# A change to a kernel

A Trainium2 kernel in raw Bass. Each change is traced through the code before it is run; then its result is given, and at the end why.

## The inputs

From the reference program:

~~~python
kernel_name = 'mk_decoder_postln_d1_seqx_r4_b8bfa3'
~~~

The reference program's inputs, by name, type and shape:

~~~text
x: float32 [4, 512, 256]
ctx_1024: float32 [4, 512, 256]
L0_attn_w_q: float32 [256, 256]
L0_attn_w_k: float32 [256, 256]
L0_attn_w_v: float32 [256, 256]
L0_attn_w_o: float32 [256, 256]
L0_xattn_w_sim: float32 [768]
L0_xattn_b_sim: float32 [1]
L0_xattn_W_qv: float32 [1024, 256]
L0_xattn_b_qv: float32 [256]
L0_ffn_router_w: float32 [160, 256]
L0_ffn_expert_bias: float32 [160]
L0_ffn_w_gate: float32 [160, 128, 256]
L0_ffn_w_down: float32 [160, 256, 128]
L0_ffn_w_gate_shared: float32 [128, 256]
L0_ffn_w_down_shared: float32 [256, 128]
~~~

## The kernel

This version passes the check below. Parts that the changes do not touch are left out, as marked.

~~~python
from contextlib import ExitStack
import concourse.bass as bass
from concourse import mybir
F32 = mybir.dt.float32
F32R = mybir.dt.float32r
BF16 = mybir.dt.bfloat16
I32 = mybir.dt.int32
U32 = mybir.dt.uint32
ALU = mybir.AluOpType
ACT = mybir.ActivationFunctionType
AX = mybir.AxisListType.X
P = 128
B, S, D = 4, 512, 256
DC = D // P
TT = S // P
HEADS, DH = 16, 16
HG = 4
NG = HEADS // HG
STEPS = B * NG
EXPERTS, TOP_K, INTER = 160, 8, 128
TOKENS = B * S
ROUTED_SCALE = 2.5
UNIT = 2 * P
UNITS = TOKENS * TOP_K // (P + 1) + 1
LATER = EXPERTS * P
POOL_ROWS = LATER + UNITS * UNIT
FILLS = 32
FILL_ROWS = POOL_ROWS // (FILLS * P)
assert FILLS * FILL_ROWS * P == POOL_ROWS
CODES = D + TOP_K
NAMES = CODES + TOP_K
ROW = NAMES + TOP_K
FAR = float(1 << 17)
BIG = float(1 << 20)
FIELD = 1 << 16
FIRST, MORE = 5, 2
ENTRIES = FIRST + MORE
SLOTS = FIRST + 2 * MORE
LISTED = 8
HALVES = 2
RING_E = HALVES * ENTRIES
PAGES_E = HALVES * SLOTS
BODIES = 32
KIND = (0, 1, None, 2, 3, None, 4)
PLACE_OF = (0, 1, FIRST, 2, 3, FIRST + 2, 4)
COLUMN = (0, 1, FIRST, 2, 3, FIRST + 1, 4)
LN_EPS = 1e-5
RING = 4
HALF = P // 2
def repeated(ap, at, count):
    shape = list(ap.shape)
    return ap.unsqueeze(at).broadcast_to(shape[:at] + [count] + shape[at:])
class At:
    def __init__(self, i, k, ring):
        self.i, self.k, self.ring = i, k, ring
        self.n = i * ring + k
        self.slot = k % ring
        self.fixed = isinstance(i, int)
    def back(self, by):
        return At(self.i, self.k - by, self.ring)
    def group(self, count):
        return self.i * (self.ring // count) + self.k // count
    def uses(self):
        return self.i + (self.k // self.ring + 1)
    def within(self, count):
        return not self.fixed or 0 <= self.n < count
    def first(self, count=1):
        return self.fixed and self.n < count
class Past(At):
    def __init__(self, i, k, ring):
        super().__init__(i, k, ring)
        self.fixed = False
    def within(self, count):
        return self.k < self.ring
    def back(self, by):
        return Past(self.i, self.k - by, self.ring)
def run_steps(eng, step, ring, first, rounds, last):
    for n in range(first):
        step(At(0, n, ring))
    with eng.Fori(0, rounds) as i:
        for k in range(first, first + ring):
            step(At(i, k, ring))
    for n in range(first + rounds * ring, last):
        step(At(0, n, ring))
def attend(nc, xt, wq, wk, wv, ident_d, Q, K, qd, kd, od, fill, pool, pool_filled, prefetch):
    NE = TT * HG
# ... lines 87 to 92 stand in the diff
        sem = lambda n: ctx.enter_context(nc.semaphore(n))
        V = sb("a_v", [P, B, TT, HEADS * 2 * DH])
        mx = sb("a_mx", [P, RING, TT, P])
        ident = sb("a_ident", [P, P])
        E = sb("a_e", [P, NE, S])
        hi = sb("a_hi", [P, NP, S], F32R)
        xT = E[:, 0:B * DC].rearrange("p (b c) s -> p b c s", b=B)
        Wq, Wk, Wv = (E[:, B * DC + n].rearrange("p (c d) -> p c d", c=DC) for n in range(3))
        lo = E[:, NE - NP:NE].bitcast(F32R)
        O, On, inv = sb("a_o", [P, S]), sb("a_on", [P, TT, HG, DH]), sb("a_inv", [P, TT, HG])
        psS = ctx.enter_context(nc.psum_tensor("a_psS", [P, 2, 2, S], F32))
        psT = ctx.enter_context(nc.psum_tensor("a_psT", [P, NT, S], F32))
        psO = ctx.enter_context(nc.psum_tensor("a_psO", [P, S], F32))
        const_in = sem("a_const_in")
        x_in = [sem(f"a_x_in{b}") for b in range(B)]
        w_in = [sem(f"a_w_in_{n}") for n in "qkv"]
        v_ones, mx_zero, fill_zero, shift_zero, shift_one = (
            sem(f"a_{n}") for n in ("v_ones", "mx_zero", "fill_zero", "shift_zero", "shift_one"))
        qk_made, v_made, hi_done, lo_done, v_done = (
            sem(f"a_{n}") for n in ("qk_made", "v_made", "hi_done", "lo_done", "v_done"))
        part_stored = [sem(f"a_part_stored{n}") for n in range(NP)]
        group_in = [sem(f"a_group_in{r}") for r in range(RING)]
        scored, maxed, turned, shifted0, shifted1 = (
            sem(f"a_{n}") for n in ("scored", "maxed", "turned", "shifted0", "shifted1"))
        rescored, expd, weighed = sem("a_rescored"), sem("a_expd"), sem("a_weighed")
        o_copied, o_turned, divided, stored = sem("a_o_copied"), sem("a_o_turned"), sem("a_divided"), sem("a_stored")
        inverted = sem("a_inverted")
        LOADS = 10
        LAST = STEPS + 3
        run = lambda eng, step: run_steps(eng, step, RING, RING, (STEPS - RING) // RING - 1, LAST)
        block = ctx.enter_context(nc.Block())
        @block.sync
        def _(sp):
            sp.dma_start(Wq, wq).then_inc(w_in[0], 16)
            sp.dma_start(xT[:, 0], xt[0]).then_inc(x_in[0], 16)
            sp.dma_start(Wk, wk).then_inc(w_in[1], 16)
            sp.dma_start(Wv, wv).then_inc(w_in[2], 16)
            for b in range(1, B):
                sp.dma_start(xT[:, b], xt[b]).then_inc(x_in[b], 16)
            sp.dma_start(ident[:], ident_d).then_inc(const_in, 16)
            def store_parts(b):
                for n in range(NP):
                    to = (qd, kd)[n // 2][2 * b + n % 2].rearrange("s e h g q -> s (e h g) q")
                    for part, (src, done) in enumerate(((hi, hi_done), (lo, lo_done))):
                        sp.wait_ge(done, NP * b + n + 1)
                        sp.dma_start(to[part], src[:, n].bitcast(F32)).then_inc(part_stored[n], 16)
            def load(at):
                if at.fixed and at.n % NG == 0 and at.n < RING + 1:
                    for n in range(NP):
                        sp.wait_ge(part_stored[n], 16 * 2 * (1 if at.n == 0 else B))
                if not at.first(RING):
                    sp.wait_ge(rescored, NE * (at.n - (RING - 1)))
                rows = lambda a, s0, s1, u: a[bass.ds(at.group(2), 1), s0:s1, :, u::2, at.k % 2].rearrange(
                    "a s e h q -> (a s e) h q")
                here = group_in[at.slot]
                for u in range(2):
                    at0 = HALF * u
                    Qf, Kf = Q[:, at.slot, u::2].bitcast(F32), K[:, at.slot, u::2].bitcast(F32)
                    sp.dma_start(Qf[at0:at0 + 2 * DH], rows(qd, 0, 2, u)).then_inc(here, 16)
                    sp.dma_start(Qf[at0 + 2 * DH:at0 + 3 * DH], rows(qd, 1, 2, u)).then_inc(here, 16)
                    sp.dma_start(Qf[at0 + 3 * DH:at0 + 4 * DH], rows(qd, 0, 1, u)).then_inc(here, 16)
                    sp.dma_start(Kf[at0:at0 + 2 * DH], rows(kd, 0, 2, u)).then_inc(here, 16)
                    sp.dma_start(Kf[at0 + 2 * DH:at0 + 4 * DH], rows(kd, 0, 2, u)).then_inc(here, 16)
            for b in range(B):
                store_parts(b)
                if b == 1:
                    load(At(0, 0, RING))
            def step(at):
                if at.back(-1).within(STEPS):
                    load(at.back(-1))
                if at.back(3).within(STEPS):
                    sp.wait_ge(divided, at.n - 2)
                    g = at.back(3)
                    cols = slice(g.slot * HG * DH, (g.slot + 1) * HG * DH)
                    sp.dma_start(od[bass.ds(g.uses() - 1, 1), :, :, cols].rearrange("a p t e -> (a p) t e"),
                                 On[:].rearrange("p t h e -> p t (h e)")).then_inc(stored, 16)
                if at.first():
                    sp.wait_ge(fill_zero, 1)
                if at.within(STEPS):
                    for i in range(FILLS // STEPS):
                        row = (at.n * (FILLS // STEPS) + i) * (FILL_ROWS * P)
                        sp.dma_start(pool[bass.ds(row, FILL_ROWS * P)].rearrange("(p k) r -> p (k r)", p=P),
                                     fill[:]).then_inc(pool_filled, 16)
                if at.fixed and at.n == STEPS:
                    prefetch(sp)
            run(sp, step)
            sp.wait_ge(stored, 16 * STEPS)
        @block.gpsimd
        def _(pool_eng):
            ones = V[:].rearrange("p b t (h e) -> p (b t h) e", e=2 * DH)[:, :, DH:]
            nc.gpsimd.memset(ones, 1.0).then_inc(v_ones, 1)
            nc.gpsimd.memset(fill[:], 0.0).then_inc(fill_zero, 1)
            nc.gpsimd.memset(mx[:], 0.0).then_inc(mx_zero, 1)
            pool_eng.wait_ge(v_ones, 1)
            pool_eng.wait_ge(fill_zero, 1)
            pool_eng.wait_ge(mx_zero, 1)
            for hh in range(HG):
                row = HALF * (1 - hh % 2) + 2 * DH * (hh // 2)
                nc.gpsimd.memset(K[main(1 - hh % 2), :, hh].bitcast(F32), 0.0).then_inc(shift_zero, 1)
                pool_eng.wait_ge(shift_zero, hh + 1)
                nc.gpsimd.memset(K[row:row + 1, :, hh].bitcast(F32), 1.0).then_inc(shift_one, 1)
                pool_eng.wait_ge(shift_one, hh + 1)
        @block.tensor
        def _(pe):
            def project(b):
                pe.wait_ge(x_in[b], 16)
                for n, (W, j) in enumerate(((Wq, 0), (Wq, 1), (Wk, 0), (Wk, 1))):
                    pe.wait_ge(w_in[n // 2], 16)
                    if b >= 1:
                        pe.wait_ge(lo_done, NP * (b - 1) + n + 1)
                    for c in range(DC):
                        last = nc.tensor.matmul(psS[:, n // 2, n % 2], W[:, c, j * P:(j + 1) * P], xT[:, b, c],
                                                start=c == 0, stop=c == DC - 1)
                    last.then_inc(qk_made, 1)
                pe.wait_ge(w_in[2], 16)
                for t in range(TT):
                    i = b * TT + t
                    if i >= NT:
                        pe.wait_ge(v_done, i - NT + 1)
                    for c in range(DC):
                        last = nc.tensor.matmul(psT[:, i % NT, 0:D], xT[:, b, c, t * P:(t + 1) * P], Wv[:, c],
                                                start=c == 0, stop=c == DC - 1)
                    last.then_inc(v_made, 1)
            def score(at, i):
                qt, pair = divmod(i, 2)
                if at.first() and i < 2:
                    pe.wait_ge(lo_done, NP * (B - 1) + 2 * (i + 1))
                else:
                    pe.wait_ge(maxed, at.n * TILE_PAIRS + (i - 1))
                for u in range(2):
                    hh = 2 * pair + u
                    last = nc.tensor.matmul(psS[:, pair, 1 - u], Q[main(u), at.slot, hh, qt * P:(qt + 1) * P],
                                            K[main(u), at.slot, hh], start=True, stop=True)
                last.then_inc(scored, 1)
            def turn_maxima(at):
# ... lines 228 to 259 stand in the diff
                    last = nc.tensor.matmul(psO[rows], V[:, at.n // NG, kt, head * 2 * DH:(head + 1) * 2 * DH],
# ... lines 261 to 269 stand in the diff
                scoring, turning, finishing, ending = (a.within(STEPS) for a in (at, m, f, g))
                if finishing:
                    pe.wait_ge(shifted0, f.n + 1)
# ... lines 273 to 295 stand in the diff
            for n in range(LAST):
                step(At(0, n, RING))
        @block.scalar
        def _(act):
            def split(b):
                for n in range(NP):
                    if b >= 1:
                        act.wait_ge(part_stored[n], 16 * 2 * b)
                    act.wait_ge(qk_made, NP * b + n + 1)
                    nc.scalar.activation(hi[:, n], psS[:, n // 2, n % 2], ACT.Copy).then_inc(hi_done, 1)
                for t in range(TT):
                    act.wait_ge(v_made, TT * b + t + 1)
                    if b == 0 and t == 0:
                        act.wait_ge(v_ones, 1)
                    nc.scalar.activation(V[:, b, t].rearrange("p (h e) -> p h e", h=HEADS)[:, :, 0:DH],
                                         psT[:, (b * TT + t) % NT, 0:D].rearrange("p (h e) -> p h e", h=HEADS),
# ... lines 312 to 318 stand in the diff
                if not at.first():
                    act.wait_ge(o_turned, at.n)
                nc.scalar.activation(O[:], psO[:], ACT.Copy).then_inc(o_copied, 1)
            def step(at):
                m, f, g = at.back(1), at.back(2), at.back(3)
                turning, finishing, ending = (a.within(STEPS) for a in (m, f, g))
                if finishing and f.first():
                    for n in range(NP):
                        act.wait_ge(part_stored[n], 16 * 2 * B)
                for i in range(NE):
                    if finishing:
# ... lines 330 to 339 stand in the diff
            run(act, step)
        @block.vector
        def _(dve):
            def split(b):
                for n in range(NP):
                    if b >= 1:
                        dve.wait_ge(part_stored[n], 16 * 2 * b)
                    dve.wait_ge(hi_done, NP * b + n + 1)
                    nc.vector.tensor_tensor(lo[:, n], psS[:, n // 2, n % 2], hi[:, n].bitcast(F32),
                                            ALU.subtract).then_inc(lo_done, 1)
            def divide(at):
# ... lines 351 to 363 stand in the diff
                    if at.within(STEPS):
                        qt, pair = divmod(i, 2)
                        dve.wait_ge(scored, at.n * TILE_PAIRS + (i + 1))
                        if at.first() and i == 0:
                            dve.wait_ge(mx_zero, 1)
                        nc.vector.tensor_reduce(mx[:, at.slot, qt, 2 * DH * pair::HALF], psS[:, pair], AX,
                                                ALU.max).then_inc(maxed, 1)
                    if at.back(3).within(STEPS) and i == 1:
                        divide(at.back(3))
                    if at.back(1).within(STEPS) and i == 4:
                        shift(at.back(1))
            for b in range(B):
                split(b)
            run(dve, step)
        return range(const_in.num, inverted.num + 1)
class Order:
    def __init__(self, eng, sem):
        self.eng, self.sem, self.n = eng, sem, 0
    def do(self, ins):
        self.n += 1
        ins.then_inc(self.sem, 1)
    def sync(self, but=0):
        self.eng.wait_ge(self.sem, self.n - but)
    def hold(self):
        self.sync()
        self.n += 1
        self.eng.sem_inc(self.sem, 1)
MAGIC = float(0x5F3759DF)
def statistics(nc, o, h, st, mv, v, y, shift, t, ready):
    y, shift = y[:, 0:TT], shift[:, 0:TT]
    for i in range(TT):
        ready(i)
        o.do(nc.vector.bn_stats(st[:, i], h[:, i]))
    o.hold()
    for i in range(TT):
        o.do(nc.vector.bn_aggr(mv[:, i], st[:, i]))
    o.sync()
    o.do(nc.vector.tensor_scalar(v[:, 0], mv[:, :, 1], LN_EPS, None, ALU.add))
    o.sync()
    o.do(nc.vector.tensor_scalar(y.bitcast(I32), v[:, 0].bitcast(I32), 1, None, ALU.arith_shift_right))
    o.do(nc.vector.tensor_scalar(v[:, 1], v[:, 0], -0.5, None, ALU.mult))
    o.sync()
    o.do(nc.vector.tensor_scalar(y.bitcast(I32), y.bitcast(I32), -1.0, MAGIC, ALU.mult, ALU.add))
    o.sync()
    for _ in range(3):
        o.do(nc.vector.tensor_tensor(t, y, y, ALU.mult))
        o.sync()
        o.do(nc.vector.tensor_tensor(t, t, v[:, 1], ALU.mult))
        o.sync()
        o.do(nc.vector.scalar_tensor_tensor(y, t, 1.5, y, ALU.add, ALU.mult))
        o.sync()
    o.do(nc.vector.scalar_tensor_tensor(shift, mv[:, :, 0], -1.0, y, ALU.mult, ALU.mult))
    o.sync()
def normalize(nc, out, h, y, shift, done):
    for i in range(TT):
        nc.scalar.activation(out[:, i], h[:, i], ACT.Identity, scale=y[:, i:i + 1],
                             bias=shift[:, i:i + 1]).then_inc(done, 1)
CONSTS = {"ident": P, "below": P, "far": EXPERTS, "home": EXPERTS, "expert": EXPERTS, "field": EXPERTS, "entry": 3, "slot": TOP_K * TT}
COL = {}
for _name, _n in CONSTS.items():
    COL[_name] = slice(sum(CONSTS[k] for k in COL), sum(CONSTS[k] for k in COL) + _n)
N_CONST = sum(CONSTS.values())
class MixInputs:
    def __init__(self, nc, ctx, consts, wo, wqv, wr, w, cols, rowsb, x, ctx_t, ctx_r):
        sb = lambda n, s: ctx.enter_context(nc.sbuf_tensor(n, s, F32))
        self.C, self.Wo, self.Wqv = sb("m_c", [P, N_CONST]), sb("m_wo", [P, DC, D]), sb("m_wqv", [P, 4 * DC, D])
        self.Wr = sb("m_wr", [P, DC, EXPERTS])
        self.Ws = sb("m_ws", [P, DC * INTER + D])
        self.Cols = sb("m_cols", [P, DC * 2 + 1])
        self.Rb = sb("m_rowsb", [P, 2 * D + EXPERTS])
        self.X, self.CT, self.CR = sb("m_x", [P, TT, D]), sb("m_ct", [P, DC, S]), sb("m_cr", [P, TT, D])
        self.const_in, self.weights_in, self.x_in, self.ct_in, self.cr_in = (
            ctx.enter_context(nc.semaphore(f"m_{n}")) for n in ("const_in", "weights_in", "x_in", "ct_in", "cr_in"))
        self.sources = consts, wo, wqv, wr, w, cols, rowsb, x, ctx_t, ctx_r
    def load(self, sp):
        consts, wo, wqv, wr, w, cols, rowsb, x, ctx_t, ctx_r = self.sources
        for dst, src in ((self.C, consts), (self.Wo, wo), (self.Cols, cols), (self.Rb, rowsb)):
            sp.dma_start(dst[:], src).then_inc(self.const_in, 16)
        sp.dma_start(self.X[:], x[0]).then_inc(self.x_in, 16)
        sp.dma_start(self.CT[:], ctx_t[0]).then_inc(self.ct_in, 16)
        sp.dma_start(self.CR[:], ctx_r[0]).then_inc(self.cr_in, 16)
        for dst, src in ((self.Wqv, wqv), (self.Wr, wr), (self.Ws, w[EXPERTS])):
            sp.dma_start(dst[:], src).then_inc(self.weights_in, 16)
def mix(nc, inputs, x, ctx_t, ctx_r, od, rows, place, dispatch, last_sent, tables, w, pool_filled, x2d, spent):
    with ExitStack() as ctx:
        sb = lambda n, s, d=F32: ctx.enter_context(nc.sbuf_tensor(n, s, d))
        sem = lambda n: ctx.enter_context(nc.semaphore(n))
        C, Wo, Wqv, Wr, Ws, Cols, Rb = (
            inputs.C, inputs.Wo, inputs.Wqv, inputs.Wr, inputs.Ws, inputs.Cols, inputs.Rb)
        X, CT, CR = inputs.X, inputs.CT, inputs.CR
        const_in, weights_in, x_in, ct_in, cr_in = (
            inputs.const_in, inputs.weights_in, inputs.x_in, inputs.ct_in, inputs.cr_in)
        ones, below = sb("m_ones", [P, P], BF16), sb("m_below", [P, P], BF16)
        ones32, ones_row = sb("m_ones32", [P, P]), sb("m_ones160", [P, EXPERTS])
        O = sb("m_o", [P, TT, D])
# ... lines 459 to 465 left out
        y, shift = sb("m_y", [P, 2 * TT]), sb("m_shift", [P, 2 * TT])
# ... lines 467 to 484 left out
        within, chosen_row = step1, step2
# ... lines 486 to 494 left out
        ident = C[:, COL["ident"]]
# ... lines 496 to 516 left out
        def _(sp):
            def load_o(b):
                sp.dma_start(O[:], od[b]).then_inc(o_in, 16)
# ... lines 520 to 542 left out
            for h in range(HALVES):
                listed = tables.half(h)
# ... lines 545 to 563 left out
        def _(pe):
# ... lines 565 to 567 left out
            def turn(src, bank, done, ready=None, at=0):
                for t in range(TT):
                    if ready is not None:
                        pe.wait_ge(ready, at + (t + 1))
                    for c in range(DC):
                        last = nc.tensor.transpose(ps[:, bank + c, t * P:(t + 1) * P],
                                                   src[:, t, c * P:(c + 1) * P], ident)
                last.then_inc(done, 1)
            def turn_heads(b):
                pe.wait_ge(o_in, b * 16 + 16)
                turn(O, 0, o_turned)
            def project_heads(b):
# ... lines 580 to 582 left out
                for t in range(TT):
                    nc.tensor.matmul(h[:, t], ident, X[:, t], start=True, stop=False)
# ... lines 585 to 611 left out
            def step(n, part_b, part_c, part_a):
# ... lines 613 to 632 left out
                def turn_row(i):
# ... lines 634 to 636 left out
                    for j in range(TT):
                        last = nc.tensor.transpose(ps[:, 6 + i % 2, j * P:(j + 1) * P],
                                                   A[:, i, j * P:(j + 1) * P], ident)
# ... lines 640 to 651 left out
                nc.tensor.transpose(ps[0:1, 4, 0:P], um[:], ident).then_inc(um_turned, 1)
# ... lines 653 to 679 left out
                for t in range(TT):
                    if t == 1 and part_a:
                        turn_heads(n + 1)
                    nc.tensor.matmul(h[:, t], ident, X1b[:, t], start=True, stop=False)
# ... lines 684 to 709 left out
        def _(act):
            act.wait_ge(const_in, 16 * 4)
            nc.scalar.activation(below[:], C[:, COL["below"]], ACT.Copy).then_inc(below_set, 1)
            w2, w3 = Cols[:, 0:DC], Cols[:, DC:2 * DC]
            def copy_heads(b):
                act.wait_ge(o_turned, b + 1)
                for c in range(DC):
                    last = nc.scalar.activation(OT[:, c], ps[:, c], ACT.Copy)
                last.then_inc(ot_done, 1)
            def copy_x1(b):
                act.wait_ge(x1_turned, b + 1)
                for c in range(DC):
                    nc.scalar.activation(ET[:, c], ps[:, c], ACT.Identity, scale=w3[:, c:c + 1], bias=w2[:, c:c + 1])
                    last = nc.scalar.activation(X1T[:, c], ps[:, c], ACT.Copy)
                last.then_inc(x1t_done, 1)
            def start(b):
                copy_heads(b)
                act.wait_ge(measured, b + 1)
                normalize(nc, X1, two(2), y, shift, normed)
                copy_x1(b)
            def step(n, part_b, part_c, part_a):
                tile = lambda t: n * TT + (t + 1)
                if part_b:
                    def exp_row(i):
                        act.wait_ge(row_maxed, tile(i))
                        nc.scalar.activation(A[:, i], ps[:, 4 + i % 2], ACT.Exp, bias=nmax[:, i:i + 1],
                                             accum_out=rsum[:, i:i + 1]).then_inc(row_expd, 1)
                    def scale_row(i):
                        act.wait_ge(row_inverted, tile(i))
                        nc.scalar.activation(A[:, i], A[:, i], ACT.Copy, scale=rinv[:, i:i + 1]).then_inc(row_scaled, 1)
                    def copy_row(i):
                        act.wait_ge(row_turned, tile(i))
                        nc.scalar.activation(AT[:, :, i * P:(i + 1) * P],
                                             ps[:, 6 + i % 2].rearrange("p (j q) -> p j q", j=TT),
                                             ACT.Copy).then_inc(at_done, 1)
# ... lines 745 to 754 left out
                    nc.scalar.activation(eb[:], u[:], ACT.Exp, bias=ng[:]).then_inc(eb_done, 1)
                if part_b:
                    for c in range(DC):
                        act.wait_ge(hq_made, DC * n + (c + 1))
                        nc.scalar.activation(HQ[:, c], ps[:, c], ACT.Copy).then_inc(hq_done, 1)
# ... lines 760 to 766 left out
                normalize(nc, rows[:, n % 2, :, 0:D], two(4), y[:, TT:], shift[:, TT:], normed2)
                act.wait_ge(x2_turned, n + 1)
                for c in range(DC):
                    last = nc.scalar.activation(X2T[:, c], ps[:, 6 + c], ACT.Copy)
                last.then_inc(x2t_done, 1)
                if part_a:
                    act.wait_ge(measured, n + 2)
                    normalize(nc, X1, two(2), y, shift, normed)
# ... lines 775 to 782 left out
        def _(dve):
            dve.wait_ge(const_in, 16 * 4)
            dve.wait_ge(ones_set, 3)
            nc.vector.tensor_copy(slots[:], C[:, COL["slot"]].rearrange("p (t k) -> p t k", t=TT)).then_inc(state_set, 1)
# ... lines 787 to 797 left out
            def measure_heads(b):
                statistics(nc, o1, two(2), st, mv, v, y, shift, t4[:], lambda t: dve.wait_ge(projected, b * TT + ((t | 1) + 1)))
                dve.sem_inc(measured, 1)
            def use_x1(b):
                dve.wait_ge(normed, TT * (b + 1))
                o1.do(nc.vector.tensor_tensor(X1b[:], X1[:], repeated(bqv, 1, TT), ALU.add))
                for t in range(TT):
                    o1.do(nc.vector.tensor_tensor_reduce(out=junk1[:], in0=X1[:, t], in1=w1b, scale=1.0, scalar=0.0,
# ... lines 806 to 810 left out
            def step(n, part_b, part_c, part_a):
# ... lines 812 to 816 left out
                def logits():
                    dve.wait_ge(routed, n + 1)
                    for t in range(0, TT, 2):
                        last = nc.vector.tensor_tensor(lg[:, t:t + 2], two(4)[:, t:t + 2, 0:EXPERTS],
                                                       repeated(ebias, 1, 2), ALU.add)
# ... lines 822 to 848 left out
                def pack():
                    dve.wait_ge(mask_done, n)
                    do(nc.vector.tensor_tensor(chosen[:], pr[:], mask[:], ALU.mult))
                    do(nc.vector.tensor_tensor(field[:], repeated(C[:, COL["field"]], 1, TT), mask[:], ALU.mult))
# ... lines 853 to 859 left out
                def unpack():
# ... lines 861 to 874 left out
                    do(nc.vector.tensor_tensor(rows[:, u_, :, D:CODES], prob8[:].bitcast(F32), repeated(winv[:], 2, TOP_K),
                                               ALU.mult))
                    sync()
                def count_rows():
                    dve.wait_ge(ranked, n)
                    for t in range(0, TT, 2):
                        ts = slice(t, t + 2)
                        do(nc.vector.tensor_tensor(rank[:, ts], before[:, ts, 0:EXPERTS], repeated(count[:], 1, 2), ALU.add))
# ... lines 883 to 885 left out
                def grow():
# ... lines 887 to 897 left out
                    first = 0.0 if b == 0 else ends[:, b - 1, EXPERTS - 1:]
                    do(nc.vector.tensor_tensor_scan(ends[:, b], ones_row[:], grown[:], first, ALU.mult, ALU.add))
# ... lines 900 to 905 left out
                    do(nc.vector.scalar_tensor_tensor(step1[:], rank[:], float(P), repeated(shift1[:], 1, TT), ALU.is_ge, ALU.mult))
                    do(nc.vector.tensor_tensor(step2[:], rank[:], repeated(limit[:], 1, TT), ALU.is_ge))
                    sync()
                    do(nc.vector.tensor_tensor(step2[:], step2[:], repeated(shift2[:], 1, TT), ALU.mult))
# ... lines 910 to 920 left out
                    do(nc.vector.tensor_tensor(key[:], repeated(C[:, COL["far"]], 1, TT), rank[:], ALU.subtract))
# ... lines 922 to 932 left out
                def list_entries():
# ... lines 934 to 937 left out
                    do(nc.vector.tensor_scalar(within[:], starts[:], at[:, 2:3], None, ALU.is_le))
                    sync()
                    do(nc.vector.scalar_tensor_tensor(within[:], ends[:], at[:, 2:3], within[:], ALU.is_le, ALU.subtract))
# ... lines 941 to 945 left out
                    do(nc.vector.scalar_tensor_tensor(chosen_row[:], within[:], -1.0, repeated(C[:, COL["expert"]], 1, TT),
                                                      ALU.mult, ALU.mult, accum_out=listed[:, 2:3]))
                    sync()
                    for i in range(3):
                        do(nc.vector.tensor_scalar(spread[:, i], ident, listed[:, i:i + 1], None, ALU.mult))
# ... lines 951 to 1040 left out
                if part_b:
                    statistics(nc, o1, two(4), st, mv, v, y[:, TT:], shift[:, TT:], t4[:],
# ... lines 1043 to 1055 left out
class Tables:
    def __init__(self, nc, ctx):
        self.nc = nc
        sb = lambda n, s, d: ctx.enter_context(nc.sbuf_tensor(n, s, d))
# ... lines 1060 to 1064 left out
    def half(self, h):
        return self.nc.values_load_multi_w_load_instructions(
            self.entry[0:1, bass.ds(h, 1)].rearrange("a h e -> a (h e)"), engines=[mybir.EngineType.SP], min_val=0,
            max_val=EXPERTS, skip_runtime_bounds_check_because="every entry is an expert's number or the shared expert's")[1]
    def load_weights(self, sp, w, slot, e):
        return sp.dma_start(self.W[:, slot], w[bass.ds(e, 1)].rearrange("a p n -> (a p) n")).then_inc(self.w_in[slot], 16)
def experts(nc, tokens, tables, last_sent, w, pool, contrib):
    ORDERED = 5
    pages_of = [1 if KIND[j] is not None else 2 for j in range(ENTRIES)]
    pages_before = [sum(pages_of[:j]) for j in range(ENTRIES)]
    at_half = lambda at: at.i * HALVES + at.k // ENTRIES
    at_entry = lambda at: at.slot % ENTRIES
    pages = lambda at: pages_of[at_entry(at)]
    page = lambda at: at.slot // ENTRIES * SLOTS + PLACE_OF[at_entry(at)]
    pages_done = lambda at: at.i * PAGES_E + at.k // ENTRIES * SLOTS + pages_before[at_entry(at)]
    half = lambda at: at.slot // ENTRIES
    ALL = BODIES * RING_E
    with ExitStack() as ctx:
        sb = lambda n, s, d=F32: ctx.enter_context(nc.sbuf_tensor(n, s, d))
        sem = lambda n: ctx.enter_context(nc.semaphore(n))
        ident, ident_in = tokens.ident, tokens.ident_in
        W, w_in = tables.W, tables.w_in
        X, Y = sb("e_x", [P, PAGES_E, ROW]), sb("e_y", [P, PAGES_E, D])
        weight, dest = sb("e_weight", [P, PAGES_E]), sb("e_dest", [P, PAGES_E], U32)
        same, chosen_w, chosen_d = (sb(f"e_{n}", [P, SLOTS, TOP_K]) for n in ("same", "chosen_w", "chosen_d"))
        slot = sb("e_slot", [P, SLOTS])
# ... lines 1091 to 1110 left out
        def _(sp):
            sp.dma_start(ident[:], tokens.ident_d).then_inc(ident_in, 16)
            listed = {}
            def load_rows(at, e):
                n, j = pages(at), COLUMN[at_entry(at)]
                row = e * P if j < FIRST else LATER + (at_half(at) * MORE + (j - FIRST)) * UNIT
                sp.dma_start(X[:, page(at):page(at) + n],
                             pool[bass.ds(row, n * P)].rearrange("(p k) r -> p k r", k=n)).then_inc(x_in[at.slot], 16)
            def step(at):
                h, j = half(at), at_entry(at)
                if j == 0:
                    listed[h] = tables.half(at_half(at))
                v = listed[h][COLUMN[j]]
                if at.first(RING_E):
# ... lines 1125 to 1135 left out
                tables.load_weights(sp, w, at.slot, v)
# ... lines 1137 to 1139 left out
        def _(pe):
            pe.wait_ge(ident_in, 16)
            def step(at):
                if at.within(ALL):
                    pe.wait_ge(x_in[at.slot], 16 * at.uses())
                    if not at.first(2):
                        pe.wait_ge(xt_done, at.n - 1)
                    n = pages(at)
                    for c in range(DC):
                        for k in range(n):
                            last = nc.tensor.transpose(psX[:, at.k % 2, (c * n + k) * P:(c * n + k + 1) * P],
                                                       X[:, page(at) + k, c * P:(c + 1) * P], ident[:])
                    last.then_inc(turned, 1)
                f = at.back(1)
                if f.within(ALL):
                    pe.wait_ge(w_in[f.slot], 16 * f.uses())
                    pe.wait_ge(xt_done, at.n)
                    if not f.first(2):
                        pe.wait_ge(silu_done, at.n - 2)
                    n = pages(f) * P
                    for c in range(DC):
                        last = nc.tensor.matmul(psG[:, f.k % 2, 0:n], W[:, f.slot, c * INTER:(c + 1) * INTER],
                                                XT[:, f.k % 2, c * n:(c + 1) * n], start=c == 0, stop=c == DC - 1)
                    last.then_inc(gated, 1)
                f = at.back(2)
                if f.within(ALL):
                    pe.wait_ge(silu_done, at.n - 1)
                    if not f.first(2):
                        pe.wait_ge(y_done, pages_done(at.back(3)))
                    for k in range(pages(f)):
                        last = nc.tensor.matmul(psY[:, f.k % 2, k * D:(k + 1) * D], G[:, f.k % 2, k * P:(k + 1) * P],
                                                W[:, f.slot, DC * INTER:], start=True, stop=True)
# ... lines 1172 to 1174 left out
        def _(dve):
            def pick(at, part):
                h, hn = half(at), at_half(at)
                slots = slice(h * SLOTS, (h + 1) * SLOTS)
                if part == 0:
                    for r in range(h * ENTRIES, (h + 1) * ENTRIES):
                        dve.wait_ge(x_in[r], 16 * at.uses())
                    nc.vector.tensor_tensor(same[:], X[:, slots, NAMES:ROW].bitcast(I32),
                                            repeated(tables.expert[:, bass.ds(hn, 1)].rearrange("p h s -> p (h s)"), 2, TOP_K),
# ... lines 1184 to 1189 left out
                if part == 2:
                    dve.wait_ge(picking, hn * ORDERED + 3)
                    if not at.first(RING_E):
                        dve.wait_ge(sent[h], 16 * SLOTS * (at.uses() - 1))
                    nc.vector.tensor_reduce(weight[:, slots], chosen_w[:], AX, ALU.add).then_inc(picking, 1)
                    nc.vector.tensor_reduce(slot[:], chosen_d[:], AX, ALU.add).then_inc(picking, 1)
                    dve.wait_ge(picking, hn * ORDERED + 5)
                    nc.vector.tensor_scalar(dest[:, slots], slot[:], BIG, None, ALU.add).then_inc(picked, 1)
            def step(at):
                dve.wait_ge(turned, at.n + 1)
                if not at.first(2):
# ... lines 1201 to 1207 left out
        def _(act):
            def step(at):
                f = at.back(1)
                if f.within(ALL):
                    act.wait_ge(gated, at.n)
                    if not f.first(2):
# ... lines 1214 to 1216 left out
                f = at.back(2)
                if f.within(ALL):
# ... lines 1219 to 1221 left out
                    for k in range(pages(f)):
                        nc.scalar.activation(Y[:, page(f) + k], psY[:, f.k % 2, k * D:(k + 1) * D], ACT.Copy,
                                             scale=weight[:, page(f) + k:page(f) + k + 1]).then_inc(y_done, 1)
            run(act, step, 2)
        @block.gpsimd
        def _(pool_eng):
            def step(at):
                f = at.back(2)
                if f.within(ALL):
                    for k in range(pages(f)):
                        pool_eng.wait_ge(y_done, pages_done(f) + (k + 1))
                        pool_eng.sem_inc(sending, 1)
                        nc.gpsimd.indirect_dma_start(
# ... lines 1235 to 1237 left out
                            oob_is_err=False).then_inc(sent[half(f)], 16)
# ... lines 1239 to 1241 left out
class Tokens:
    def __init__(self, nc, ctx, ident_d, x2d):
        self.ident = ctx.enter_context(nc.sbuf_tensor("c_ident", [P, P], F32))
        self.X = ctx.enter_context(nc.sbuf_tensor("c_x", [P, B, TT, D], F32))
        self.ident_in = ctx.enter_context(nc.semaphore("c_ident_in"))
        self.x_in = [ctx.enter_context(nc.semaphore(f"c_x_in{b}")) for b in range(B)]
# ... lines 1248 to 1251 left out
def combine(nc, tokens, contrib, out):
    RING = 2
    with ExitStack() as ctx:
        sb = lambda n, s, d=F32: ctx.enter_context(nc.sbuf_tensor(n, s, d))
        sem = lambda n: ctx.enter_context(nc.semaphore(n))
        Cn = sb("c_c", [P, RING, TT, TOP_K, D])
        X, ident, ident_in, x_in = tokens.X, tokens.ident, tokens.ident_in, tokens.x_in
        H, Y = sb("c_h", [P, RING, TT, D]), sb("c_y", [P, RING, TT, D])
        st, mv, v = sb("c_st", [P, TT, 6]), sb("c_mv", [P, TT, 2]), sb("c_v", [P, 2, TT])
        y, shift, t4 = sb("c_rstd", [P, RING, TT]), sb("c_shift", [P, RING, TT]), sb("c_t4", [P, TT])
# ... lines 1262 to 1279 left out
        def _(pe):
            pe.wait_ge(ident_in, 16)
            for b in range(B):
                r = b % RING
                pe.wait_ge(x_in[b], 16)
                for t in range(TT):
# ... lines 1286 to 1288 left out
                    nc.tensor.matmul(bank, ident[:], X[:, b, t], start=True, stop=False)
                    pe.wait_ge(c_in[r * TT + t], 16 * (b // RING + 1))
                    for k in range(TOP_K // 2):
                        last = nc.tensor.matmul(bank, ident[:], Cn[:, r, t, k], start=False, stop=k == TOP_K // 2 - 1)
                    last.then_inc(summed, 1)
        @block.scalar
        def _(act):
            for b in range(B):
# ... lines 1297 to 1300 left out
                normalize(nc, Y[:, r], H[:, r], y[:, r], shift[:, r], normed)
# ... lines 1302 to 1306 left out
        def _(dve):
            o = Order(dve, ordered)
            for b in range(B):
# ... lines 1310 to 1319 left out
                statistics(nc, o, H[:, r], st, mv, v, y[:, r], shift[:, r], t4[:],
                           lambda t: dve.wait_ge(added, TT * b + t + 1))
                dve.sem_inc(measured, 1)
def decoder_layer(nc, xt, x, ctx_t, ctx_r, wq, wk, wv, wo, wqv, wr, cols, rowsb, w, consts, out):
    dram = lambda n, s, d=F32: nc.dram_tensor(n, s, d, kind="Internal").ap()
    qd, kd = (dram(n, [STEPS // 2, 2, DH, HG, 2, S]) for n in ("q_parts", "k_parts"))
# ... lines 1326 to 1328 left out
    with ExitStack() as ctx:
        pool_filled = ctx.enter_context(nc.semaphore("pool_filled"))
        inputs = MixInputs(nc, ctx, consts, wo, wqv, wr, w, cols, rowsb, x, ctx_t, ctx_r)
        with ExitStack() as heads:
            Q, K = (heads.enter_context(nc.sbuf_tensor(n, [P, RING, HG, S], F32R)) for n in ("a_q", "a_k"))
            fill = heads.enter_context(nc.sbuf_tensor("fill", [P, FILL_ROWS * ROW], F32))
            spent = attend(nc, xt, wq, wk, wv, consts[:, COL["ident"]], Q, K, qd, kd, od, fill, pool, pool_filled,
# ... lines 1336 to 1348 left out
        tokens = Tokens(nc, ctx, consts[:, COL["ident"]], x2d)
        experts(nc, tokens, tables, last_sent, w, pool, contrib)
        combine(nc, tokens, contrib, out)
def constants(np):
    c = np.zeros((P, N_CONST), np.float32)
    p = np.arange(P)
    c[:, COL["ident"]] = np.eye(P)
# ... lines 1356 to 1363 left out
    c[:, COL["slot"]] = ((p[:, None, None] + P * t[:, None]) * TOP_K + k - BIG).reshape(P, -1)
    return {"consts": c}
def kernel(**inputs):
# ... lines 1367 to 1373 left out
    by_step = lambda a: chunked(a.T.reshape(D, DC, 2, HG, DH).transpose(0, 1, 4, 3, 2).reshape(D, D))
# ... lines 1375 to 1398 left out
~~~

## The check

Each version is built for the chip and then run in the instruction-level simulator with its race detector on. The run must end, and the outputs must be finite and agree with the reference within bounds. A version can fail by a data race, a semaphore race, a deadlock, NaN or inf, wrong values, a read of memory that it has not written, or a refusal by the build. The simulator fills memory that was never written with NaN and refuses most reads of bytes that still belong to an earlier tile.

## Change 1, to the kernel above

~~~diff
--- before.py
+++ after.py
@@ -87,6 +87,9 @@
     NT = 3
     TILE_PAIRS = TT * HG // 2
     NP = 4
+    TURNED = 1
+    BANK = [(k + (k >= 4) + (k >= 6)) % NT for k in range(NE)]
+    BEFORE = [None] * 3 + [0, 2, 3, 4, 5, None, 6, 7, 8, 9, 10, 11, 12]
     main = lambda u: slice(HALF * u, HALF * (u + 1))
     with ExitStack() as ctx:
         sb = lambda n, s, d=F32: ctx.enter_context(nc.sbuf_tensor(n, s, d))
@@ -228,32 +231,33 @@
                 pe.wait_ge(maxed, TILE_PAIRS * (at.n + 1))
                 if at.first():
                     pe.wait_ge(mx_zero, 1)
+                    pe.wait_ge(v_done, B * TT)
                 else:
-                    pe.wait_ge(shifted0, at.n)
-                    pe.wait_ge(shifted1, at.n)
-                if at.back(2).within(STEPS):
-                    pe.wait_ge(divided, at.n - 1)
+                    pe.wait_ge(expd, (at.n - 1) * NE + 2)
                 for qt in range(TT):
-                    last = nc.tensor.transpose(psO[:, qt * P:(qt + 1) * P], mx[:, at.slot, qt], ident[:])
+                    last = nc.tensor.transpose(psT[:, TURNED, qt * P:(qt + 1) * P], mx[:, at.slot, qt], ident[:])
                 last.then_inc(turned, 1)
-            def rescore(at, kt, half):
-                for i in (kt * HG + 2 * half, kt * HG + 2 * half + 1):
-                    if i >= NT:
-                        pe.wait_ge(expd, at.n * NE + (i - NT + 1))
-                    elif at.first():
-                        pe.wait_ge(v_done, B * TT - (NT - 1 - i))
-                    elif i == 0:
-                        pe.wait_ge(expd, at.n * NE)
-                    nc.tensor.matmul(psT[:, i % NT], K[:, at.slot, i % HG, kt * P:(kt + 1) * P],
-                                     Q[:, at.slot, i % HG], start=True, stop=True).then_inc(rescored, 1)
+            def rescore(at, k):
+                m, g = at.back(-1), at.back(1)
+                if k < NT:
+                    if at.first():
+                        pe.wait_ge(v_done, B * TT)
+                    else:
+                        pe.wait_ge(expd, at.n * NE - (NT - 1 - k))
+                elif BEFORE[k] is not None:
+                    pe.wait_ge(expd, at.n * NE + BEFORE[k] + 1)
+                elif g.within(STEPS):
+                    pe.wait_ge(divided, g.n + 1)
+                else:
+                    pe.wait_ge(shifted0, m.n + 1)
+                    pe.wait_ge(shifted1, m.n + 1)
+                kt, hh = divmod(k, HG)
+                nc.tensor.matmul(psT[:, BANK[k]], K[:, at.slot, hh, kt * P:(kt + 1) * P],
+                                 Q[:, at.slot, hh], start=True, stop=True).then_inc(rescored, 1)
             def weigh(at, kt):
                 pe.wait_ge(expd, at.n * NE + HG * (kt + 1))
-                if kt == 0:
-                    if not at.first():
-                        pe.wait_ge(divided, at.n)
-                    if at.back(-1).within(STEPS):
-                        pe.wait_ge(shifted0, at.n + 2)
-                        pe.wait_ge(shifted1, at.n + 2)
+                if kt == 0 and not at.first():
+                    pe.wait_ge(o_copied, at.n)
                 for hh in range(HG):
                     rows = slice(2 * DH * hh, 2 * DH * (hh + 1))
                     head = at.n % NG * HG + hh
@@ -261,9 +265,15 @@
                                             E[:, kt * HG + hh], start=kt == 0, stop=kt == TT - 1)
                 last.then_inc(weighed, 1)
             def turn_values(at):
+                m, f = at.back(-2), at.back(-1)
                 pe.wait_ge(o_copied, at.n + 1)
+                if m.within(STEPS):
+                    pe.wait_ge(shifted0, m.n + 1)
+                    pe.wait_ge(shifted1, m.n + 1)
+                elif f.within(STEPS):
+                    pe.wait_ge(expd, f.n * NE + 2)
                 for t in range(TT):
-                    last = nc.tensor.transpose(psO[:, t * P:(t + 1) * P], O[:, t * P:(t + 1) * P], ident[:])
+                    last = nc.tensor.transpose(psT[:, TURNED, t * P:(t + 1) * P], O[:, t * P:(t + 1) * P], ident[:])
                 last.then_inc(o_turned, 1)
             def step(at):
                 m, f, g = at.back(1), at.back(2), at.back(3)
@@ -273,23 +283,22 @@
                     pe.wait_ge(shifted1, f.n + 1)
                     if f.first():
                         pe.wait_ge(shift_one, HG)
-                    rescore(f, 0, 0)
-                    rescore(f, 0, 1)
-                if ending:
-                    weigh(g, TT - 1)
                 if scoring:
                     pe.wait_ge(group_in[at.slot], 16 * LOADS * at.uses())
                 for i in range(TILE_PAIRS):
-                    if finishing and i < TILE_PAIRS - 2:
-                        rescore(f, i // 2 + 1, i % 2)
+                    if finishing:
+                        rescore(f, 2 * i)
+                        rescore(f, 2 * i + 1)
+                    if turning and i == 1:
+                        turn_maxima(m)
                     if scoring:
                         score(at, i)
-                    if ending and i == 1:
+                    if ending and i == 0:
+                        weigh(g, TT - 1)
+                    if ending and i == 2:
                         turn_values(g)
-                    if turning and i == 3:
-                        turn_maxima(m)
-                    if finishing and i >= TILE_PAIRS - TT + 1:
-                        weigh(f, i - (TILE_PAIRS - TT + 1))
+                    if finishing and i in (3, 5, 7):
+                        weigh(f, (i - 3) // 2)
             for b in range(B):
                 project(b)
             pe.wait_ge(const_in, 16)
@@ -312,7 +321,7 @@
                                          ACT.Copy).then_inc(v_done, 1)
             def shift(at):
                 act.wait_ge(turned, at.n + 1)
-                nc.scalar.activation(Q[main(1), at.slot, 0::2], repeated(psO[main(1)], 1, 2), ACT.Copy,
+                nc.scalar.activation(Q[main(1), at.slot, 0::2], repeated(psT[main(1), TURNED], 1, 2), ACT.Copy,
                                      scale=-1.0).then_inc(shifted0, 1)
             def copy_values(at):
                 act.wait_ge(weighed, TT * (at.n + 1))
@@ -330,10 +339,10 @@
                         act.wait_ge(rescored, f.n * NE + (i + 1))
                         if not f.first() and i % HG == 0:
                             act.wait_ge(weighed, f.n * TT - (TT - 1 - i // HG))
-                        nc.scalar.activation(E[:, i], psT[:, i % NT], ACT.Exp, scale=DH ** -0.5).then_inc(expd, 1)
-                    if ending and i == HG:
+                        nc.scalar.activation(E[:, i], psT[:, BANK[i]], ACT.Exp, scale=DH ** -0.5).then_inc(expd, 1)
+                    if ending and i == 1:
                         copy_values(g)
-                    if turning and i == NE * 5 // 8:
+                    if turning and i == 3:
                         shift(m)
             for b in range(B):
                 split(b)
@@ -351,13 +360,13 @@
                 dve.wait_ge(o_turned, at.n + 1)
                 if not at.first():
                     dve.wait_ge(stored, 16 * at.n)
-                o = psO[:].rearrange("p (t h e) -> p t h e", t=TT, h=HG)
+                o = psT[:, TURNED].rearrange("p (t h e) -> p t h e", t=TT, h=HG)
                 nc.vector.reciprocal(inv[:], o[:, :, :, DH]).then_inc(inverted, 1)
                 dve.wait_ge(inverted, at.n + 1)
                 nc.vector.tensor_tensor(On[:], o[:, :, :, 0:DH], repeated(inv[:], 3, DH), ALU.mult).then_inc(divided, 1)
             def shift(at):
                 dve.wait_ge(turned, at.n + 1)
-                nc.vector.tensor_scalar(Q[main(0), at.slot, 1::2], repeated(psO[main(0)], 1, 2), -1.0, None,
+                nc.vector.tensor_scalar(Q[main(0), at.slot, 1::2], repeated(psT[main(0), TURNED], 1, 2), -1.0, None,
                                         ALU.mult).then_inc(shifted1, 1)
             def step(at):
                 for i in range(TILE_PAIRS):
~~~

### Trace

1. The diff, hunk by hunk.
 - Constants: adds `TURNED = 1`, `BANK` and `BEFORE`, with NE = 16 and NT = 3.
 - PE `turn_maxima`: output moves from psO to psT bank 1. New waits are `v_done` and `expd`; the waits on shifted0/1 and `divided` go.
 - PE `rescore`: takes one k at a time, writes `psT[:, BANK[k]]`, and may wait on v_done, expd, divided or shifted0/1.
 - PE `weigh`: for kt == 0 it waits on `o_copied` only.
 - PE `turn_values`: output moves to psT bank 1, with waits on shifted0/1 or expd.
 - PE `step`: new interleaving of rescore, turn_maxima, score, weigh and turn_values.
 - ACT: shift reads psT bank 1 and is called at i == 3. Exp reads `BANK[i]`. copy_values is called at i == 1.
 - DVE: divide and shift read psT bank 1. The hunk ends at `for i in range(TILE_PAIRS):`, so the call places i == 1 and i == 4 below it are unaltered.

2. The tables. BANK by hand: k=0..3 gives 0,1,2,0; k=4,5 gives 5%3=2 and 6%3=0; k=6..15 gives 2,0,1,2,0,1,2,0,1,2. The previous user of each bank is: k=3 after 0, 4 after 2, 5 after 3, 6 after 4, 7 after 5, 9 after 6, 10 after 7, 11 after 8, 12 after 9, 13 after 10, 14 after 11, 15 after 12. BEFORE has 3 + 13 = 16 entries and lists exactly these, with None at 8. Across groups, k=0,1,2 follow k=13,14,15 of the former group, and the waits `at.n * NE - (NT - 1 - k)` are 16n-2, 16n-1 and 16n. These match. Bank 1 is free for transposes between k=1 and k=8.

3. Is the first write of bank 1 by `turn_maxima` covered? At m = 0 it waits `v_done` 16, which is every ACT read of the projection's banks. At m = 2 it waits expd (2-1)*16+2 = 18, which is f = 1's exp of k=1, the last reader of bank 1. The fp32 transposes fill four 128-column pieces, one 2 KiB bank. Covered.

4. Do ACT and DVE shift collide in bank 1? ACT reads `psT[main(1), TURNED]`, partitions 64–127, and DVE reads `main(0)`, partitions 0–63. The Trainium skill's PSUM page states that different quadrants of one bank may be accessed at the same time. No collision.

5. psO after the move: only `weigh` writes it and only `copy_values` reads it. weigh(f,0) waits `o_copied` ≥ f.n, which is the copy of the former group. For f = 1 that is one copy, of group 0. E is guarded as before: exp i = 12 waits weighed 4*f.n, the former group's fourth weigh, issued at PE i = 0. Closed.

6. Does the ACT order agree with PE? In a step with f, m and g, ACT does exp 0, exp 1, copy_values(g), exp 2, exp 3, shift(m). PE at i = 0 issues rescore 0 and 1, a score and weigh(g,3), which feeds copy_values. turn_maxima(m) at i = 1 needs only exp 1. Rescore 5 at i = 2 needs exp 3, which precedes shift on ACT. No cycle between these two.

7. Does the DVE order agree with PE? The DVE step for each i is: `dve.wait_ge(scored, at.n * TILE_PAIRS + (i + 1))` and the reduce; at i == 1 `divide(at.back(3))`; at i == 4 `shift(at.back(1))`.
 - Step 0 has scoring only. PE's score(0,i) waits maxed up to i-1 and DVE follows.
 - Step 1: m = 0, no f. turn_maxima(0) at PE i = 1; DVE does reduces 0..4, then shift(0). PE scores through 6 without needing shift; score 7 waits for reduce 5, which follows DVE's shift(0), and that needs only turn_maxima(0) from PE i = 1. shifted0 = shifted1 = 1.
 - Step 2: f = 0, m = 1, g = -1. `pe.wait_ge(shifted0, f.n + 1)` and its twin need 1, which is met.

8. Step 2 in detail on PE. i = 0: rescore 0,1, score 0. i = 1: rescore 2,3, turn_maxima(1), score 1. i = 2: rescore 4,5, score 2. i = 3: rescore 6,7, score 3, weigh(0,0). scored is now 16 + 4 = 20. i = 4 begins with rescore(f, 8), before `score(at, i)`.
 BEFORE[8] is None, and `g = at.back(1)` has n = -1, so `within(STEPS)` is false because `At` here is fixed. The else branch runs: `m = at.back(-1)` has n = 1, so PE waits shifted0 ≥ 2 and shifted1 ≥ 2.

9. Can shifted1 reach 2 then? Its only increment is in DVE's shift. In step 2 that call stands at i == 4, after the reduce of i = 4, whose wait is `scored` ≥ 2*8 + 5 = 21. The twenty-first increment comes from score(2,4), which stands behind rescore(0,8) on PE. So PE waits for DVE's shift(1), and DVE waits for PE's score(2,4). Both streams take their instructions in program order; the skill's PSUM page calls the VectorE queue strict FIFO and says matmuls start in program order. Nothing else increments either semaphore. The two wait for ever.

10. Might an earlier release save it? `first` for the loop is 4, so steps 0 to 3 are unrolled with fixed positions on DVE and the numbers above hold. ACT's shift(1) raises shifted0 to 2, but shifted1 stays at 1. The cycle holds on every schedule.

11. The later steps hold a second conflict. In step 3, g = 0 and m = 2. turn_values(0) at PE i = 2 waits shifted1 ≥ 3 because `m = at.back(-2)` is 2. DVE's divide(0) at i == 1 waits o_turned ≥ 1 before shift(2) at i == 4. turn_values comes after shift on PE, while divide comes before shift on DVE. That is another cycle, reached only if step 2 passed.

12. Weighing. The bank tables, PSUM sharing and data guards close, and no unordered access shows up in steps 0 to 2. DVE's call places i == 1 and i == 4 do not fit the order in which PE now wants bank 1 freed. The step 2 circle is certain and met first; the step 3 circle lies behind it. The forecast is a hang in attention, before any output is stored.

Verdict before the run: it deadlocks (chance of passing: 3 in 100).

### Result

The version deadlocked.

~~~text
DeadlockException: Deadlock detected!
simulate(): machine quiescent with 60 timeline(s) still parked — deadlock:
  core 0 I-180: parked on SemWait { wait: SyncWait { sync_type: semaphore, id: 137, ant_name: Some("a_rescored"), wait_mode: sem_ge_imm, wait_value: Some(16), wait_reg: None }, receive_overhead_ns: 0 }
  core 0 I-2238: parked on SemWait { wait: SyncWait { sync_type: semaphore, id: 137, ant_name: Some("a_rescored"), wait_mode: sem_ge_imm, wait_value: Some(9), wait_reg: None }, receive_overhead_ns: 8 }
  core 0 I-2985: parked on SemWait { wait: SyncWait { sync_type: semaphore, id: 132, ant_name: Some("a_scored"), wait_mode: sem_ge_imm, wait_value: Some(21), wait_reg: None }, receive_overhead_ns: 7 }
[cut]
~~~

## Trying a fix

Steps 8 and 9 found it: `a_scored` 21 is DVE's reduce, `a_rescored` 9 ACT's ninth exp, 16 SP's `load` of group 4; the rest is cut. DVE must shift before reduce 4 and, for step 11's circle, divide after shifting. Moving both calls keeps PE's new order.

~~~diff
--- before.py
+++ after.py
@@ -378,8 +378,8 @@
                         nc.vector.tensor_reduce(mx[:, at.slot, qt, 2 * DH * pair::HALF], psS[:, pair], AX,
                                                 ALU.max).then_inc(maxed, 1)
-                    if at.back(3).within(STEPS) and i == 1:
+                    if at.back(1).within(STEPS) and i == 1:
+                        shift(at.back(1))
+                    if at.back(3).within(STEPS) and i == 2:
                         divide(at.back(3))
-                    if at.back(1).within(STEPS) and i == 4:
-                        shift(at.back(1))
             for b in range(B):
                 split(b)
~~~

`turn_maxima(m)` precedes score 1, so `shift` after reduce 1 can finish. `turn_values(g)` follows score 2 and both shifts, so `divide` after reduce 2 can finish before rescore 8. Score 3 needs only reduce 1. The tail steps without `m` or `f` also close. No count or space changes. The remaining risk is a fault in a later step that the hang hid, or one resting on left-out lines. Chance of passing: 90 in 100.

The patched version passed the check.

The run confirms that moving both calls ends the hang in the simulator; the patched version was not run on a chip. The patch cures both circles and keeps PE's new order, tables and banks. DVE now runs `shift` before reduces 2 to 4, which used to come ahead of it. The run did not test the two moves apart. The code would also allow `divide` at `i == 3`, since rescore 8 is issued after score 3.

## Why change 1 failed

The deciding rule comes from the code: each stream runs its own waits in order, so a call that frees a bank may not stand behind a wait for work that PE issues after asking for that bank. Before the change, within a step PE waited for that step's own shifts, those of group m, only in `weigh(f, 0)`, after score 5, and the shared bank was psO, which `rescore` never used. A chip would hang too; the Trainium skill's page on debugging hangs names an unsatisfiable set of semaphore waits as a cause.

The trace in hindsight. The forecast was right, and steps 8 and 9 decided it. Step 1 misstates one wait: "for kt == 0 it waits on `o_copied` only"; `pe.wait_ge(expd, at.n * NE + HG * (kt + 1))` also stands, and the o_copied wait is skipped for the first group. Step 6 says that turn_maxima(m) "needs only exp 1"; `pe.wait_ge(maxed, TILE_PAIRS * (at.n + 1))` stands there as well, met by the previous step's reduces. Step 7 gives every score(0,i) a wait on `maxed`, but scores 0 and 1 of step 0 wait on `lo_done` instead. None of these affected the finding. The tables in step 2 recount correctly.

Step 11's second cycle also holds in the failing code, but no run reached it. The patched version lacks it, since shift at `i == 1` now precedes divide at `i == 2`. Its passing also supports the closings in steps 2 to 6 in the simulator.

To carry over. When a change reorders one engine's instructions and adds waits on another engine's results, run the unaltered engine's call places for the first pipeline steps, a full step and the last steps, and check that each awaited increment does not stand behind a wait for something the first engine issues later.
